# A change to a kernel

A Trainium2 kernel in Tile for eight cores. Each change is traced through the code before it is run; then its result is given, and at the end why.

## The inputs

From the reference program:

~~~python
kernel_name = 'mk_recurrent_d1_jaxref_r8_56355d'
~~~

The reference program's inputs, by name, type and shape, before any split over the cores:

~~~text
L0_attn_x: bfloat16 [4, 1024, 256]
L0_attn_w_q: bfloat16 [256, 256]
L0_attn_w_k: bfloat16 [256, 64]
L0_attn_w_v: bfloat16 [256, 64]
L0_attn_w_o: bfloat16 [256, 256]
L0_attn_attn_norm_w: bfloat16 [256]
L0_attn_moe_norm_w: bfloat16 [256]
L0_attn_gate_w: bfloat16 [256, 8]
L0_attn_w1: bfloat16 [8, 256, 128]
L0_attn_w3: bfloat16 [8, 256, 128]
L0_attn_w2: bfloat16 [8, 128, 256]
L0_ffn_gate_w: bfloat16 [704, 256]
L0_ffn_up_w: bfloat16 [704, 256]
L0_ffn_down_w: bfloat16 [256, 704]
L0_ffn_gate_s: bfloat16 [704]
L0_ffn_up_s: bfloat16 [704]
L0_ffn_down_s: bfloat16 [256]
~~~

## The kernel

This version passes the check below.

~~~python
from contextlib import ExitStack
import numpy as np
import concourse.bass as bass
import concourse.tile as tile
from concourse import mybir
from concourse.masks import make_identity
F32 = mybir.dt.float32
BF = mybir.dt.bfloat16
FP = mybir.dt.float16
FR = mybir.dt.float32r
AF = mybir.ActivationFunctionType
ALU = mybir.AluOpType
AX = mybir.AxisListType
ET = mybir.EngineType
EPS = 1e-5
NEG = -30000.0
def input_shard_spec():
    return {}
def _tables():
    half = 8
    inv = 1.0 / (10000.0 ** (np.arange(half, dtype=np.float64) / half))
    part = np.arange(128)
    a, i64 = part % 2, part // 2
    par = np.stack([a, 1 - a])
    posk = 128 * np.arange(8)[None, None, :] + (2 * i64 + par)[:, :, None]
    posq = 256 * np.arange(4)[None, None, :] + 2 * part[None, :, None] + np.arange(2)[:, None, None]
    def cs(pos, scale):
        ang = pos[..., None].astype(np.float32) * inv.astype(np.float32)
        c, s = np.cos(ang.astype(np.float64)) * scale, np.sin(ang.astype(np.float64)) * scale
        cc = np.repeat(c, 2, axis=-1)
        ss = np.stack([-s, s], axis=-1).reshape(cc.shape)
        return cc, ss
    kc, ks = cs(posk, 1.0)
    qc, qs = cs(posq, 0.25)
    mrow = -1.5 * np.sqrt(np.log(1.0 + posq))
    mask = np.where((2 * i64 + par)[:, :, None] > 2 * np.arange(64)[None, None, :] + np.arange(2)[:, None, None], NEG, 0.0)
    tab = np.concatenate([kc.reshape(2, 128, 128), ks.reshape(2, 128, 128), qc.reshape(2, 128, 64), qs.reshape(2, 128, 64), mrow, mask], 2)
    return tab.astype(np.float32)
def _tables_full():
    inv = (1.0 / (10000.0 ** (np.arange(8, dtype=np.float64) / 8))).astype(np.float32)
    ang = np.arange(1024, dtype=np.float32)[:, None] * inv[None, :]
    c, s = np.cos(ang.astype(np.float64)), np.sin(ang.astype(np.float64))
    rope = np.concatenate([np.repeat(c, 2, axis=-1), np.stack([-s, s], axis=-1).reshape(1024, 16)], 1)
    mask = np.where(np.arange(-1024, 1024)[None, :] > np.arange(128)[:, None], -1e30, 0.0)
    return rope.astype(np.float32), mask.astype(np.float32)
def kernel(tc, ins, outs):
    nc = tc.nc
    out = outs[0]
    V, S, G, PE = nc.vector, nc.scalar, nc.gpsimd, nc.tensor
    tab_d = nc.inline_tensor(_tables(), name="tabs")
    rope_np, fmask_np = _tables_full()
    rope_d = nc.inline_tensor(rope_np, name="rope_full")
    fmask_d = nc.inline_tensor(fmask_np, name="mask_full")
    x = ins["L0_attn_x"]
    with (
        tc.sbuf_pool(name="cst", bufs=1) as cst,
        tc.sbuf_pool(name="wk", bufs=2) as wk,
        tc.psum_pool(name="pss", bufs=2) as pss,
        tc.psum_pool(name="pso", bufs=1) as pso,
        tc.psum_pool(name="psm", bufs=3) as psm,
    ):
        wq = cst.tile([128, 2, 384], BF, name="wq")
        S.dma_start(out=wq[:, :, 256:320], in_=ins["L0_attn_w_k"].rearrange("(c d) n -> d c n", d=128))
        S.dma_start(out=wq[:, :, 320:384], in_=ins["L0_attn_w_v"].rearrange("(c d) n -> d c n", d=128))
        S.dma_start(out=wq[:, :, 0:256], in_=ins["L0_attn_w_q"].rearrange("(c d) n -> d c n", d=128))
        nwT = cst.tile([128, 2, 2], BF, name="nwT")
        S.dma_start(out=nwT[:, 0], in_=ins["L0_attn_attn_norm_w"][:].rearrange("(c d) -> d c", d=128))
        pid = nc.sync.partition_id()
        p_sp = pid % 2
        xb = x[bass.ds(pid // 2, 1), :, :].rearrange("b (j i p) d -> i (b j) p d", i=128, p=2)
        xs = cst.tile([128, 2, 4, 256], BF, name="xs")
        tab = cst.tile([128, 452], F32, name="tab_s")
        for j0, j1 in ((0, 1), (1, 4)):
            for a in range(2):
                nc.sync.dma_start(out=xs[:, a, j0:j1], in_=xb[:, j0:j1, bass.ds(p_sp if a == 0 else 1 - p_sp, 1), :].rearrange("i j a d -> i j (a d)"))
        nc.sync.dma_start(out=tab[:], in_=tab_d[bass.ds(p_sp, 1), :, :].rearrange("a p f -> (a p) f"))
        tabk_c = tab[:, 0:128].rearrange("p (b f) -> p b f", b=8)
        tabk_s = tab[:, 128:256].rearrange("p (b f t) -> p b f t", b=8, t=2)
        maskf = tab[:, 388:452]
        sc_b = cst.tile([128, 2, 6], BF, name="sc_b")
        dsB = cst.tile([128, 256], BF, name="dsB")
        nc.sync.dma_start(out=dsB[:], in_=ins["L0_ffn_down_s"][:].partition_broadcast(128))
        for n, nm in enumerate(("L0_ffn_gate_s", "L0_ffn_up_s")):
            nc.sync.dma_start(out=sc_b[:, n, 0:5], in_=ins[nm][0:640].rearrange("(k p) -> p k", p=128))
            nc.sync.dma_start(out=sc_b[:, n, 5:6], in_=ins[nm][576:704].rearrange("(k p) -> p k", p=128))
        gT = cst.tile([128, 2, 2, 704], BF, name="gT")
        dT = cst.tile([128, 6, 256], BF, name="dT")
        for n, nm in enumerate(("L0_ffn_gate_w", "L0_ffn_up_w")):
            for c in range(2):
                nc.sync.dma_start_transpose(gT[:, n, c, :], ins[nm][:, c * 128:(c + 1) * 128])
        for k in range(6):
            i0 = min(128 * k, 576)
            nc.sync.dma_start_transpose(dT[:, k, :], ins["L0_ffn_down_w"][:, i0:i0 + 128])
        wo = cst.tile([128, 2, 256], BF, name="wo")
        nc.sync.dma_start(out=wo[:], in_=ins["L0_attn_w_o"].rearrange("(c d) n -> d c n", d=128))
        gw = cst.tile([128, 2, 8], BF, name="gw")
        nc.sync.dma_start(out=gw[:], in_=ins["L0_attn_gate_w"].rearrange("(c d) n -> d c n", d=128))
        nc.sync.dma_start(out=nwT[:, 1], in_=ins["L0_attn_moe_norm_w"][:].rearrange("(c d) -> d c", d=128))
        w1 = cst.tile([128, 2, 8, 128], BF, name="w1")
        w3 = cst.tile([128, 2, 8, 128], BF, name="w3")
        w2 = cst.tile([128, 8, 256], BF, name="w2")
        for c in range(2):
            nc.sync.dma_start(out=w1[:, c], in_=ins["L0_attn_w1"][:, c * 128:(c + 1) * 128, :].rearrange("e d i -> d e i"))
            nc.sync.dma_start(out=w3[:, c], in_=ins["L0_attn_w3"][:, c * 128:(c + 1) * 128, :].rearrange("e d i -> d e i"))
        nc.sync.dma_start(out=w2[:], in_=ins["L0_attn_w2"].rearrange("e i d -> i e d"))
        epsb = cst.tile([128, 2], F32, name="epsb")
        V.memset(epsb[:, 0:1], EPS)
        V.memset(epsb[:, 1:2], EPS * EPS)
        dum = cst.tile([128, 2], F32, name="dum")
        S.activation(dum[:, 0:1], epsb[:, 0:1], AF.Sqrt)
        mhalf = cst.tile([128, 1], F32, name="mhalf")
        G.memset(mhalf[:], -0.5)
        identf = cst.tile([128, 128], F32, name="identf")
        make_identity(nc, identf[:])
        identh = cst.tile([128, 128], FP, name="identh")
        G.tensor_copy(identh[:], identf[:])
        ident = cst.tile([128, 128], BF, name="ident")
        G.tensor_copy(ident[:], identf[:])
        zero = cst.tile([128, 512], BF, name="zero")
        V.memset(zero[:], 0.0)
        Kp = cst.tile([128, 8, 4, 64], FP, name="Kp")
        V.memset(Kp[:, :, :, 48:64].bitcast(mybir.dt.uint16), 0x3C00)
        Qp = cst.tile([128, 4, 16, 64], FP, name="Qp")
        G.memset(Qp[:, :, :, 48:64], 0.0)
        Va = cst.tile([128, 8, 4, 32], FP, name="Va")
        G.memset(Va[:, :, :, 17:32], 0.0)
        G.memset(Va[:, :, :, 16:17], 1.0)
        wr = cst.tile([128, 2, 384], FR, name="wr")
        S.copy(wr[:, :, 256:384], wq[:, :, 256:384])
        for c in range(2):
            for gp in range(2):
                S.copy(wr[:, c, 128 * gp:128 * gp + 128].rearrange("p (r g f) -> p r g f", r=4, g=2),
                       wq[:, c, 128 * gp:128 * gp + 128].rearrange("p (g r f) -> p r g f", r=4, g=2))
        nwf = cst.tile([128, 2, 2], F32, name="nwf")
        V.tensor_copy(nwf[:, 0], nwT[:, 0])
        xnT = cst.tile([128, 2, 4, 128, 2], FR, name="xnT")
        xoT = cst.tile([128, 2, 4, 128], FP, name="xoT")
        xno = cst.tile([128, 4, 256], FP, name="xno")
        KT = [cst.tile([128, 2, 8, 128], FP, name=f"KT{gg}") for gg in range(2)]
        for gg in range(2):
            G.memset(KT[gg][64 - 64 * gg:128 - 64 * gg], 0.0)
        QT = cst.tile([128, 2, 4, 4, 128], FP, name="QT")
        gff = cst.tile([128, 4, 256], BF, name="gff")
        hd = cst.tile([128, 6, 512], BF, name="hd")
        maskb = cst.tile([128, 64], BF, name="maskb")
        scf = cst.tile([128, 2, 6], F32, name="scf")
        sch = cst.tile([128, 6], F32, name="sch")
        scp = cst.tile([128, 6], F32, name="scp")
        mine = [cst.tile([128, 256], BF, name=f"mine{j}") for j in range(4)]
        rzs = cst.tile([128, 4, 16], F32, name="rzs")
        okm = cst.tile([128, 16], BF, name="okm")
        G.memset(okm[:], 0.0)
        oks = cst.tile([128, 8, 16], BF, name="oks")
        ones = cst.tile([128, 1], BF, name="ones")
        G.memset(ones[:], 1.0)
        every = [cst.tile([128, 8, 256], BF, name=f"every{j}") for j in range(4)]
        lnst = {}
        def stats(t0, t1):
            n = t1 - t0
            st = cst.tile([128, 2, n, 6], F32, name=f"st{t0}")
            mv = cst.tile([128, 2, n, 2], F32, name=f"mv{t0}")
            for u in range(n):
                for a in range(2):
                    V.bn_stats(st[:, a, u], xs[:, a, t0 + u])
                    V.bn_aggr(mv[:, a, u], st[:, a, u])
            sd = cst.tile([128, 3, n], F32, name=f"sd{t0}")
            rr = cst.tile([128, 3, n], F32, name=f"rr{t0}")
            nb = cst.tile([128, n], F32, name=f"nb{t0}")
            def finish():
                if t0 < 2:
                    S.activation(sd[:, 0:2], mv[:, :, :, 1], AF.Sqrt, bias=epsb[:, 1:2], scale=1.0 + EPS)
                    S.activation(sd[:, 2], mv[:, 0, :, 1], AF.Sqrt, bias=epsb[:, 0:1])
                    if t0 == 1:
                        S.activation(dum[:, 1:2], sd[:, 0, 0:1], AF.Exp)
                    yield
                    V.reciprocal(rr[:], sd[:])
                else:
                    G.tensor_scalar(sd[:, 0:2], mv[:, :, :, 1], 1.0 + EPS, EPS * EPS, ALU.mult, ALU.add)
                    G.tensor_scalar(sd[:, 2], mv[:, 0, :, 1], EPS, 0.0, ALU.add, ALU.add)
                    G.tensor_tensor(rr[:], sd[:], mhalf[:].unsqueeze(2).to_broadcast([128, 3, n]), ALU.pow)
                    yield
                for u in range(n):
                    V.tensor_scalar(nb[:, u:u + 1], mv[:, 0, u, 0:1], rr[:, 2, u:u + 1], -1.0, ALU.mult, ALU.mult)
                    lnst[t0 + u] = (mv[:, :, u], rr[:, :, u], nb[:, u:u + 1])
                yield
            return finish()
        def center(j):
            mv, rr, nb = lnst[j]
            xc = wk.tile([128, 2, 256], F32, name="xc")
            for a in range(2):
                V.tensor_scalar(xc[:, a], xs[:, a, j], mv[:, a, 0:1], rr[:, a:a + 1], ALU.subtract, ALU.mult)
            return xc
        heavy = [False]
        def prep(j, xc, pre=False):
            for _ in (0,):
                pTs = []
                big = pss.tile([128, 2, 512], F32, name="sp") if pre else None
                for c in range(2):
                    pT = big[:, c, 0:256].rearrange("p (a i) -> p a i", a=2) if pre else psm.tile([128, 2, 128], F32, name="pT", tag="m")
                    for a in range(2):
                        PE.transpose(pT[:, a], xc[:, a, c * 128:(c + 1) * 128], identf[:])
                    pTs.append(pT)
                yield
                if j == 2:
                    yield
                    yield
                for c in range(2):
                    S.activation(xnT[:, c, j].rearrange("p i a -> p a i"), pTs[c][:] if not pre else pTs[c], AF.Copy, scale=nwf[:, 0, c:c + 1])
                yield
            b0 = 2 * j
            pk = psm.tile([128, 2, 128], F32, name="pk", tag="m")
            for hh in range(2):
                for c in range(2):
                    PE.matmul(pk[:, hh], xnT[:, c, j, 64 * hh:64 * hh + 64].rearrange("p i a -> p (i a)"), wr[:, c, 256:384], start=c == 0, stop=c == 1)
            pq = psm.tile([128, 256], F32, name="pq", tag="m")
            for c in range(2):
                PE.matmul(pq[:], xnT[:, c, j, :, 0], wr[:, c, 0:256], start=c == 0, stop=c == 1)
            yield
            heavy[0] = not pre
            def krope():
                k1 = wk.tile([128, 2, 4, 16], F32, name="k1")
                k2 = wk.tile([128, 2, 4, 8, 2], F32, name="k2")
                k3 = wk.tile([128, 2, 4, 16], F32, name="k3")
                V.tensor_tensor(k1[:], pk[:, :, 0:64].rearrange("p h (g f) -> p h g f", g=4),
                                tabk_c[:, b0:b0 + 2].unsqueeze(2).to_broadcast([128, 2, 4, 16]), ALU.mult)
                kv = pk[:, :, 0:64].rearrange("p h (g f t) -> p h g f t", g=4, t=2)
                for t in range(2):
                    V.tensor_tensor(k2[:, :, :, :, t], kv[:, :, :, :, 1 - t],
                                    tabk_s[:, b0:b0 + 2, :, t].unsqueeze(2).to_broadcast([128, 2, 4, 8]), ALU.mult)
                V.tensor_tensor(k3[:], k1[:], k2[:].rearrange("p h g f t -> p h g (f t)"), ALU.add)
                kp = Kp[:, b0:b0 + 2].rearrange("p b g s -> p (b g) s")
                k3v = k3[:].rearrange("p h g f -> p (h g) f")
                G.tensor_copy(kp[:, :, 0:16], k3v)
                V.tensor_copy(kp[:, :, 32:48], k3v)
                V.tensor_tensor(kp[:, :, 16:32], k3v, kp[:, :, 32:48], ALU.subtract)
                (S.copy if j == 0 else V.tensor_copy)(Va[:, b0:b0 + 2, :, 0:16], pk[:, :, 64:128].rearrange("p h (g f) -> p h g f", g=4))
            qc = tab[:, 256 + 16 * j:272 + 16 * j]
            qs = tab[:, 320 + 16 * j:336 + 16 * j].rearrange("p (f t) -> p f t", t=2)
            q1 = wk.tile([128, 16, 16], F32, name="q1")
            q2 = wk.tile([128, 16, 8, 2], F32, name="q2")
            q3 = wk.tile([128, 16, 16], F32, name="q3")
            qp = Qp[:, j]
            def qrope():
                V.tensor_tensor(q1[:], pq[:].rearrange("p (h f) -> p h f", h=16), qc.unsqueeze(1).to_broadcast([128, 16, 16]), ALU.mult)
                qv = pq[:].rearrange("p (h f t) -> p h f t", h=16, t=2)
                for t in range(2):
                    V.tensor_tensor(q2[:, :, :, t], qv[:, :, :, 1 - t], qs[:, :, t].unsqueeze(1).to_broadcast([128, 16, 8]), ALU.mult)
            def qslots():
                (G if j == 3 else V).tensor_tensor(q3[:], q1[:], q2[:].rearrange("p h f t -> p h (f t)"), ALU.add)
                (S.copy if pre else G.tensor_copy)(qp[:, :, 0:32].rearrange("p h (u f) -> p h u f", u=2), q3[:].unsqueeze(2).to_broadcast([128, 16, 2, 16]))
            def qbound():
                l1 = wk.tile([128, 16], F32, name="l1")
                V.tensor_reduce(l1[:], q3[:], axis=AX.X, op=ALU.add, apply_absolute_value=True)
                V.tensor_scalar(qp[:, :, 48], l1[:], tab[:, 384 + j:385 + j], None, ALU.mult)
                (G if j == 3 else V).tensor_tensor(qp[:, :, 32:48], q3[:], qp[:, :, 0:16], ALU.subtract)
            def ktrans():
                if j == 0:
                    pkt = pss.tile([128, 2, 1024], FP, name="sp0", tag="sp")[:, 0, 0:512].rearrange("p (g h i) -> p g h i", g=2, h=2)
                else:
                    pkt = psm.tile([128, 2, 2, 128], FP, name="pkt", tag="m")[:]
                for hh in range(2):
                    for gp in range(2):
                        PE.transpose(pkt[:, gp, hh], Kp[:, b0 + hh, 2 * gp:2 * gp + 2].rearrange("p g s -> p (g s)"), identh[:])
                yield
                for gg in range(2):
                    (S.copy if j == 0 else V.tensor_copy)(KT[gg][64 * gg:64 * gg + 64, :, b0:b0 + 2, :], pkt[64 * gg:64 * gg + 64])
                yield
            def qtrans():
                pqt = psm.tile([128, 2, 4, 128], FP, name="pqt", tag="m")
                for gp in range(2):
                    for r in range(4):
                        PE.transpose(pqt[:, gp, r], Qp[:, j, 8 * gp + 2 * r:8 * gp + 2 * r + 2].rearrange("p g s -> p (g s)"), identh[:])
                yield
                if j == 0:
                    V.tensor_copy(QT[:, 0, j], pqt[:, 0])
                    S.copy(QT[:, 1, j], pqt[:, 1])
                else:
                    V.tensor_copy(QT[:, :, j], pqt[:])
                yield
            if j == 1:
                qrope()
                yield
                qslots()
                qbound()
                krope()
                yield
                yield from qtrans()
                yield from ktrans()
                return
            krope()
            qrope()
            qslots()
            if not pre:
                yield
                yield
            qbound()
            heavy[0] = False
            yield
            yield from ktrans()
            yield from qtrans()
        def own(j):
            mv, rr, nb = lnst[j]
            if j == 0:
                S.activation(xno[:, j], xs[:, 0, j], AF.Identity, bias=nb, scale=rr[:, 2:3])
            else:
                V.tensor_scalar(xno[:, j], xs[:, 0, j], mv[:, 0, 0:1], rr[:, 2:3], ALU.subtract, ALU.mult)
        def ownT(jj):
            pX = psm.tile([128, 2, 2, 128], FP, name="pX", tag="m")
            for u in range(2):
                for c in range(2):
                    PE.transpose(pX[:, c, u], xno[:, 2 * jj + u, c * 128:(c + 1) * 128], identh[:])
            yield
            S.copy(xoT[:, :, 2 * jj:2 * jj + 2], pX[:])
            yield
        def ffn_scales():
            G.tensor_copy(nwf[:, 1], nwT[:, 1])
            G.tensor_copy(scf[:], sc_b[:])
            G.tensor_scalar(sch[:], scf[:, 0], 0.5, 0.0, ALU.mult, ALU.add)
            G.tensor_tensor(scp[:], sch[:], scf[:, 1], ALU.mult)
            G.memset(scp[0:64, 5:6], 0.0)
            G.tensor_scalar(dsB[:], dsB[:], 0.5, 0.0, ALU.mult, ALU.add)
        def ffn_scale_down(k):
            G.tensor_tensor(dT[:, k], dT[:, k], dsB[:], ALU.mult)
        early = [False]
        def ffn_hidden(k):
            i0 = min(128 * k, 576)
            pg = psm.tile([128, 512], F32, name="pg", tag="m")
            for c in range(2):
                PE.matmul(pg[:], gT[:, 0, c, i0:i0 + 128], xoT[:, c].rearrange("p j i -> p (j i)"), start=c == 0, stop=c == 1)
            yield
            th = wk.tile([128, 512], BF, name="thf")
            S.activation(th[:], pg[:], AF.Tanh, scale=sch[:, k:k + 1])
            sg = wk.tile([128, 512], BF, name="sg")
            V.scalar_tensor_tensor(sg[:], th[:], 1.0, pg[:], ALU.add, ALU.mult)
            early[0] = False
            yield
            pu = psm.tile([128, 512], F32, name="pu", tag="m")
            for c in range(2):
                PE.matmul(pu[:], gT[:, 1, c, i0:i0 + 128], xoT[:, c].rearrange("p j i -> p (j i)"), start=c == 0, stop=c == 1)
            yield
            V.scalar_tensor_tensor(hd[:, k, :], pu[:], scp[:, k:k + 1], sg[:], ALU.mult, ALU.mult)
            early[0] = k < 5
            yield
        def ffn_out(j):
            py = psm.tile([128, 256], F32, name="py", tag="m")
            for k in range(6):
                PE.matmul(py[:], hd[:, k, j * 128:(j + 1) * 128], dT[:, k], start=k == 0, stop=k == 5)
            yield
            th = wk.tile([128, 256], BF, name="thg")
            S.activation(th[:], py[:], AF.Tanh)
            V.scalar_tensor_tensor(gff[:, j], th[:], 1.0, py[:], ALU.add, ALU.mult)
            yield
        units = [(j, b, gp) for j in range(4) for b in range(2 * j + 2) for gp in range(2)]
        sps, Os, aos = {}, {}, {}
        def geom(n):
            j, b, gp = units[n]
            lo = 64 if b == 2 * j + 1 else 0
            return j, b, gp, lo, 128 - lo
        def scores(n):
            if n >= len(units):
                return
            j, b, gp, lo, w = geom(n)
            sp = sps[n] if n in sps else pss.tile([128, 2, 512], F32, name="sp")
            diag = b >= 2 * j
            for gg in range(2):
                PE.matmul(sp[:, gg, 0:4 * w], KT[gg][:, gp, b, :], QT[:, gp, j, :, lo:128], start=True, stop=not diag)
            if diag:
                for gg in range(2):
                    PE.matmul(sp[:, gg, 0:4 * w].rearrange("p (r q) -> p r q", r=4)[:, :, 0:64], ident[:],
                              maskb[:].unsqueeze(1).to_broadcast([128, 4, 64]), start=False, stop=True)
            sps[n] = sp
        def expo(n):
            j, b, gp, lo, w = geom(n)
            pt = wk.tile([128, 2, 512], BF, name="pt", bufs=4)
            S.activation(pt[:, :, 0:4 * w], sps.pop(n)[:, :, 0:4 * w], AF.Exp)
            return pt
        def pv(n, pts):
            j, b, gp, lo, w = geom(n)
            if b == 0:
                Os[j] = pso.tile([128, 4, 128], F32, name="O")
            for g in range(4):
                PE.matmul(Os[j][32 * g:32 * g + 32, :, lo:128], Va[:, b, g, :], pts[g // 2][:, g % 2, 0:4 * w].rearrange("p (r q) -> p r q", r=4),
                          start=b == 0, stop=b == 2 * j + 1, tile_position=(0, 32 * g))
        def finalize(j):
            ot = wk.tile([128, 4, 128], F32, name="ot")
            if j == 3:
                S.copy(ot[:, 0:2], Os[j][:, 0:2])
                V.tensor_copy(ot[:, 2:4], Os[j][:, 2:4])
            else:
                S.copy(ot[:], Os[j][:])
            aos[j] = ot
        def gap():
            yield
            yield
        def post(j, narrow=False, tail=False):
            yield from post_tile(None, xno[:, j], gff[:, j], xs[:, 0, j], mine[j][:], j, narrow, tail)
        def post_tile(ao, xn, gf, xr, dst, j=None, narrow=False, tail=False):
            if tail:
                both0 = pss.tile([128, 2, 512], F32, name="sp")
            def fill(n):
                if tail:
                    for i in range(n):
                        PE.matmul(both0[:, i % 2, :], zero[:, 0:128], zero[:], start=True, stop=True)
            fill(3)
            if ao is None:
                pao = psm.tile([128, 4, 4, 32], F32, name="pao", tag="m")
                for r in range(4):
                    PE.transpose(pao[:, r].rearrange("p g f -> p (g f)"), aos[j][:, r], identf[:])
                fill(3)
                yield
                rz = rzs[:, j].rearrange("p (a b) -> p a b", a=4)
                V.reciprocal(rz, pao[:, :, :, 16])
                ao = wk.tile([128, 16, 16], FP, name="ao")
                V.tensor_tensor(ao[:].rearrange("p (g r) f -> p r g f", g=4), pao[:, :, :, 0:16], rz.unsqueeze(3).to_broadcast([128, 4, 4, 16]), ALU.mult)
                yield
            pat = psm.tile([128, 2, 128], FP, name="pat", tag="m")
            for c in range(2):
                PE.transpose(pat[:, c], ao[:].rearrange("p h f -> p (h f)")[:, c * 128:(c + 1) * 128], identh[:])
            fill(2)
            yield
            aoT = wk.tile([128, 2, 128], FP, name="aoT")
            V.tensor_copy(aoT[:], pat[:])
            yield
            po = psm.tile([128, 256], F32, name="po", tag="m")
            for c in range(2):
                PE.matmul(po[:], aoT[:, c], wo[:, c], start=c == 0, stop=c == 1)
            fill(9)
            yield
            s1 = wk.tile([128, 256], F32, name="s1")
            V.tensor_tensor(s1[:], po[:], xn, ALU.add)
            if tail:
                clip = wk.tile([128, 64], F32, name="clip")
                V.tensor_scalar(clip[:], rzs[:].rearrange("p a b -> p (a b)"), 1e-30, 1e30, ALU.max, ALU.min)
                V.tensor_tensor(clip[:], clip[:], rzs[:].rearrange("p a b -> p (a b)"), ALU.is_equal)
                V.tensor_reduce(okm[:, 0:1], clip[:], axis=AX.X, op=ALU.min)
            if j in (1, 2):
                yield
                yield
            sq = wk.tile([128, 256], BF, name="sq")
            ss = wk.tile([128, 1], F32, name="ss")
            S.activation(sq[:], s1[:], AF.Square, accum_out=ss[:])
            yield
            yield
            rstd = wk.tile([128, 1], F32, name="rstd")
            ms = wk.tile([128, 1], F32, name="ms")
            V.tensor_scalar(ms[:], ss[:], 1.0 / 256, EPS, ALU.mult, ALU.add)
            G.tensor_tensor(rstd[:], ms[:], mhalf[:], ALU.pow)
            hm = wk.tile([128, 256], FP, name="hm")
            V.tensor_scalar(hm[:], s1[:], rstd[:], None, ALU.mult)
            if tail:
                send_flag()
            base = wk.tile([128, 256], F32, name="base")
            def make_base():
                G.tensor_tensor(base[:], s1[:], gf, ALU.mult)
                G.tensor_tensor(base[:], base[:], xr, ALU.add)
            if tail:
                make_base()
            yield
            pht = psm.tile([128, 2, 128], FP, name="pht", tag="m")
            for c in range(2):
                PE.transpose(pht[:, c], hm[:, c * 128:(c + 1) * 128], identh[:])
            yield
            hmT = wk.tile([128, 2, 128], FP, name="hmT")
            for c in range(2):
                V.tensor_scalar(hmT[:, c], pht[:, c], nwf[:, 1, c:c + 1], None, ALU.mult)
            yield
            hT = wk.tile([128, 8, 128], BF, name="hT")
            cw = wk.tile([128, 8], BF, name="cw")
            def proj(w, hh, dst):
                for e4 in range(4):
                    for c in range(2):
                        PE.matmul(dst[:, e4], w[:, c, hh * 4 + e4], hmT[:, c], start=c == 0, stop=c == 1)
            def gu(hh):
                pg = psm.tile([128, 4, 128], F32, name="pg2", tag="m")
                pu = psm.tile([128, 4, 128], F32, name="pu2", tag="m")
                proj(w1, hh, pg)
                proj(w3, hh, pu)
                return pg, pu
            def silu(pg):
                sg = wk.tile([128, 4, 128], BF, name="sg2")
                if tail:
                    S.activation(sg[:], pg[:], AF.Silu)
                else:
                    th2 = wk.tile([128, 4, 128], BF, name="th2")
                    S.activation(th2[:], pg[:], AF.Tanh, scale=0.5)
                    V.scalar_tensor_tensor(sg[:], th2[:], 1.0, pg[:], ALU.add, ALU.mult)
                return sg
            def mul(sg, pu):
                su = wk.tile([128, 4, 128], BF, name="su2")
                V.tensor_tensor(su[:], pu[:], sg[:], ALU.mult)
                return su
            def act(pg, pu):
                return mul(silu(pg), pu)
            def cmat(hh):
                pc = psm.tile([128, 4, 128], F32, name="pc2", tag="m")
                for e4 in range(4):
                    e = hh * 4 + e4
                    PE.matmul(pc[:, e4], cw[:, e:e + 1].to_broadcast([128, 128]), ident[:], start=True, stop=True)
                return pc
            pl = psm.tile([128, 8], F32, name="pl", tag="m")
            for c in range(2):
                PE.matmul(pl[:], hmT[:, c], gw[:, c], start=c == 0, stop=c == 1)
            if tail:
                pg0 = both0[:, 0].rearrange("p (e t) -> p e t", e=4)
                pu0 = pss.tile([128, 2, 512], F32, name="sp")[:, 0].rearrange("p (e t) -> p e t", e=4)
                pg1 = psm.tile([128, 4, 128], F32, name="pg2", tag="m")
                proj(w1, 0, pg0)
                proj(w3, 0, pu0)
                proj(w1, 1, pg1)
            elif not narrow:
                gu0 = gu(0)
            yield
            lg = wk.tile([128, 8], F32, name="lg")
            V.tensor_copy(lg[:], pl[:])
            mx = wk.tile([128, 8], F32, name="mx")
            V.max(mx[:], lg[:])
            nb_ = wk.tile([128, 1], F32, name="nb_")
            V.tensor_scalar(nb_[:], mx[:, 0:1], mx[:, 1:2], -0.5, ALU.add, ALU.mult)
            ge = wk.tile([128, 8], F32, name="ge")
            V.tensor_scalar(ge[:], lg[:], mx[:, 1:2], 0.5 if tail else 0.25, ALU.is_ge, ALU.mult)
            th = wk.tile([128, 8], F32, name="th")
            def weights():
                S.activation(th[:], lg[:], AF.Tanh, bias=nb_[:])
                V.scalar_tensor_tensor(cw[:], th[:], 1.0, ge[:], ALU.add, ALU.mult)
            if narrow:
                yield
                gu0 = gu(0)
                yield
                weights()
            if tail:
                sg0 = silu(pg0)
                weights()
                pc0 = cmat(0)
                pu1 = psm.tile([128, 4, 128], F32, name="pu2", tag="m")
                proj(w3, 1, pu1)
                sg1 = silu(pg1)
                su0 = mul(sg0, pu0)
                V.tensor_tensor(hT[:, 0:4], pc0[:], su0[:], ALU.mult)
                pc1 = cmat(1)
                pcs = wk.tile([128, 4, 128], BF, name="pcs")
                S.copy(pcs[:], pc1[:])
                su1 = mul(sg1, pu1)
                V.tensor_tensor(hT[:, 4:8], pcs[:], su1[:], ALU.mult)
            else:
                su0 = act(*gu0)
                yield
                gu1 = gu(1)
                yield
                if not narrow:
                    weights()
                su1 = act(*gu1)
                yield
                pc = [cmat(hh) for hh in range(2)]
                yield
                for hh, su in enumerate((su0, su1)):
                    V.tensor_tensor(hT[:, 4 * hh:4 * hh + 4], pc[hh][:], su[:], ALU.mult)
                make_base()
            yield
            py = psm.tile([128, 256], F32, name="py2", tag="m")
            for e in range(8):
                PE.matmul(py[:], hT[:, e], w2[:, e], start=e == 0, stop=e == 7)
            yield
            s2 = wk.tile([128, 256], F32, name="s2")
            V.tensor_tensor(s2[:], py[:], gf, ALU.mult)
            (V if tail else G).tensor_tensor(dst, s2[:], base[:], ALU.add)
            yield
        with ExitStack() as es:
            es.enter_context(tc.manual_schedule(engines={ET.PE, ET.Activation, ET.DVE, ET.Pool}))
            def chain(*gens):
                for g in gens:
                    yield from (g() if callable(g) else g)
            def run(g, parts):
                for _ in range(parts):
                    next(g, None)
            warm = pss.tile([128, 2, 512], F32, name="sp")
            for n in range(10):
                PE.matmul(warm[:, n % 2, 0:240], zero[:, 0:128], zero[:, 0:240], start=True, stop=True)
            def keep_warm(n):
                for i in range(n):
                    PE.matmul(sps[0][:, i % 2, :], zero[:, 0:128], zero[:], start=True, stop=True)
            fin0 = stats(0, 1)
            run(fin0, 2)
            p0 = prep(0, center(0), pre=True)
            run(p0, 1)
            fin1 = stats(1, 2)
            run(p0, 1)
            run(fin1, 1)
            fin2 = stats(2, 3)
            run(fin2, 1)
            G.tensor_copy(maskb[:], maskf)
            run(p0, 1)
            run(fin1, 1)
            p1 = prep(1, center(1), pre=True)
            run(p1, 2)
            sps[0] = pss.tile([128, 2, 512], F32, name="sp")
            keep_warm(3)
            run(p0, 2)
            run(p1, 1)
            run(p0, 1)
            run(p1, 1)
            keep_warm(1)
            run(p0, 2)
            scores(0)
            run(p1, 1)
            scores(1)
            run(fin2, 1)
            ffn_scales()
            cc = flag = okinc = None
            def send(j):
                nonlocal cc
                if cc is None:
                    cc = es.enter_context(tc.collective(replica_groups=[list(range(8))], shared_outs=[e[:] for e in every] + [oks[:]], sems=5))
                inc = cc.remote_dma_broadcast_einops(every[j][:], mine[j][:], remote_sem=cc.sems[j], repeat="R p f -> S p R f")
                if j == 3:
                    load_flag()
                cc.wait_inc(cc.sems[j], inc, acquire=[every[j][:]])
                for b in range(4):
                    nc.sync.dma_start(out=out[b, 256 * j:256 * j + 256, :].rearrange("(i p) d -> i p d", p=2), in_=every[j][:, 2 * b:2 * b + 2])
            def send_flag():
                nonlocal okinc
                okinc = cc.remote_dma_broadcast_einops(oks[:], okm[:], remote_sem=cc.sems[4], repeat="R p f -> S p R f")
            def load_flag():
                nonlocal flag
                cc.wait_inc(cc.sems[4], okinc, acquire=[oks[:]])
                okb = wk.tile([128, 1], BF, name="okb")
                V.tensor_reduce(okb[:], oks[:, :, 0], axis=AX.X, op=ALU.min)
                pcount = psm.tile([128, 1], F32, name="pcount", tag="m")
                PE.matmul(pcount[0:1, :], okb[:], ones[:], start=True, stop=True)
                bad = cst.tile([128, 1], mybir.dt.int32, name="bad")
                V.tensor_scalar(bad[0:1, :], pcount[0:1, :], 127.5, None, ALU.is_lt)
                flag = nc.values_load(bad[0:1, 0:1])
            def sends(j):
                send(j)
                yield
                yield
            cur = [0]
            early[0] = False
            def hold(n):
                while cur[0] < n:
                    yield
            laneA = chain(p1, lambda: prep(2, xcs[2]), lambda: prep(3, xcs[3]),
                          lambda: post(0, True), lambda: sends(0), lambda: post(1, True), lambda: sends(1))
            laneB = chain(ownT(0), ownT(1), *[f for k in range(6) for f in ((lambda k=k: ffn_hidden(k)),)], *[(lambda j=j: ffn_out(j)) for j in range(4)], lambda: hold(26), lambda: post(2, True), lambda: sends(2))
            pts = []
            xcs = {}
            fin = None
            next(laneA)
            for n in range(len(units)):
                cur[0] = n
                pts.append(expo(n))
                if fin is not None:
                    finalize(fin)
                    fin = None
                if n == 2:
                    fin3 = stats(3, 4)
                    run(fin3, 1)
                if n == 5:
                    run(fin3, 1)
                if n in (0, 1, 3, 5):
                    own({0: 0, 1: 1, 3: 2, 5: 3}[n])
                if n == 0:
                    scores(2)
                run(laneA, 1)
                if n == 0:
                    xcs[2] = center(2)
                if n >= 5:
                    run(laneB, 1)
                if n == 6:
                    xcs[3] = center(3)
                ahead = early[0] and not heavy[0]
                if ahead:
                    run(laneB, 1)
                if n:
                    scores(n + 2)
                j, b, gp, lo, w = geom(n)
                if gp == 1:
                    pv(n, pts[-2:])
                    if b == 2 * j + 1:
                        fin = j
                run(laneA, 1)
                if n >= 4 and not ahead:
                    run(laneB, 1)
                if 6 <= n < 12:
                    ffn_scale_down(n - 6)
            finalize(3)
            S.activation(dum[:, 1:2], epsb[:, 0:1], AF.Silu)
            p3 = post(3, tail=True)
            more = True
            while more:
                a1 = next(p3, 1)
                a2 = next(laneA, 1)
                a3 = next(laneB, 1)
                more = not (a1 and a2 and a3)
            send(3)
        with tc.If(flag != 0), tc.sbuf_pool(name="slow", bufs=1) as sl:
            kT = sl.tile([16, 4, 1024], F32, name="kT")
            Vb = sl.tile([128, 8, 64], F32, name="Vb")
            def norm(xt):
                st = sl.tile([128, 6], F32, name="st_s")
                mv = sl.tile([128, 2], F32, name="mv_s")
                V.bn_stats(st[:], xt)
                V.bn_aggr(mv[:], st[:])
                sd = sl.tile([128, 2], F32, name="sd_s")
                S.activation(sd[:, 0:1], mv[:, 1:2], AF.Sqrt, bias=epsb[:, 1:2], scale=1.0 + EPS)
                S.activation(sd[:, 1:2], mv[:, 1:2], AF.Sqrt, bias=epsb[:, 0:1])
                rr = sl.tile([128, 2], F32, name="rr_s")
                V.reciprocal(rr[:], sd[:])
                xc = sl.tile([128, 256], F32, name="xc_s")
                V.tensor_scalar(xc[:], xt, mv[:, 0:1], rr[:, 0:1], ALU.subtract, ALU.mult)
                xT = sl.tile([128, 2, 128], FR, name="xT_s")
                pT = psm.tile([128, 2, 128], F32, name="pT_s", tag="m")
                for c in range(2):
                    PE.transpose(pT[:, c], xc[:, c * 128:(c + 1) * 128], identf[:])
                for c in range(2):
                    V.tensor_scalar(xT[:, c], pT[:, c], nwf[:, 0, c:c + 1], None, ALU.mult)
                return xT, mv, rr
            def rope(o, p, tb, nh):
                t1 = sl.tile([128, 16, 16], F32, name="t1_s")
                t2 = sl.tile([128, 16, 8, 2], F32, name="t2_s")
                V.tensor_tensor(t1[:, 0:nh], p.rearrange("p (h f) -> p h f", h=nh), tb[:, 0:16].unsqueeze(1).to_broadcast([128, nh, 16]), ALU.mult)
                pv_ = p.rearrange("p (h f t) -> p h f t", h=nh, t=2)
                sn = tb[:, 16:32].rearrange("p (f t) -> p f t", t=2)
                for t in range(2):
                    V.tensor_tensor(t2[:, 0:nh, :, t], pv_[:, :, :, 1 - t], sn[:, :, t].unsqueeze(1).to_broadcast([128, nh, 8]), ALU.mult)
                V.tensor_tensor(o, t1[:, 0:nh], t2[:, 0:nh].rearrange("p h f t -> p h (f t)"), ALU.add)
            with tc.For_i(0, 4) as b:
                with tc.For_i(0, 8) as k:
                    xt = sl.tile([128, 256], BF, name="xt")
                    nc.sync.dma_start(out=xt[:], in_=x[bass.ds(b, 1), bass.ds(k * 128, 128), :].rearrange("b p d -> (b p) d"))
                    xT, _, _ = norm(xt[:])
                    pk = psm.tile([128, 128], F32, name="pk_s", tag="m")
                    for c in range(2):
                        PE.matmul(pk[:], xT[:, c], wr[:, c, 256:384], start=c == 0, stop=c == 1)
                    kr = sl.tile([128, 4, 16], F32, name="kr_s")
                    rq = sl.tile([128, 32], F32, name="rq")
                    nc.sync.dma_start(out=rq[:], in_=rope_d[bass.ds(k * 128, 128), :])
                    rope(kr[:], pk[:, 0:64], rq, 4)
                    V.tensor_copy(Vb[:, bass.ds(k, 1)], pk[:, 64:128].unsqueeze(1))
                    pt_ = psm.tile([16, 4, 128], F32, name="pt_s", tag="m")
                    for g in range(4):
                        PE.transpose(pt_[:, g], kr[:, g], identf[:])
                    V.tensor_copy(kT[:, :, bass.ds(k * 128, 128)], pt_[:])
                with tc.For_i(0, 8) as t:
                    xt = sl.tile([128, 256], BF, name="xt")
                    nc.sync.dma_start(out=xt[:], in_=x[bass.ds(b, 1), bass.ds(t * 128, 128), :].rearrange("b p d -> (b p) d"))
                    rq = sl.tile([128, 32], F32, name="rq")
                    nc.sync.dma_start(out=rq[:], in_=rope_d[bass.ds(t * 128, 128), :])
                    fm = sl.tile([128, 1024], F32, name="fm")
                    nc.sync.dma_start(out=fm[:], in_=fmask_d[:, bass.ds(1024 - t * 128, 1024)])
                    xT, mv, rr = norm(xt[:])
                    xn = sl.tile([128, 256], FP, name="xn_s")
                    V.tensor_scalar(xn[:], xt[:], mv[:, 0:1], rr[:, 1:2], ALU.subtract, ALU.mult)
                    pq = psm.tile([128, 256], F32, name="pq_s", tag="m")
                    for c in range(2):
                        PE.matmul(pq[:], xT[:, c], wr[:, c, 0:256], start=c == 0, stop=c == 1)
                    qr = sl.tile([128, 16, 16], F32, name="qr_s", tag="xc_s")
                    rope(qr[:], pq[:], rq, 16)
                    qT = sl.tile([16, 16, 128], F32, name="qT_s")
                    for h4 in range(4):
                        pt_ = psm.tile([16, 4, 128], F32, name="pt_s", tag="m")
                        for u in range(4):
                            PE.transpose(pt_[:, u], qr[:, 8 * (h4 // 2) + 2 * u + h4 % 2], identf[:])
                        V.tensor_copy(qT[:, 4 * h4:4 * h4 + 4], pt_[:])
                    ao = sl.tile([128, 16, 16], FP, name="ao_s")
                    with tc.For_i(0, 4) as g, tc.For_i(0, 4) as u:
                        h = g * 4 + u
                        sp = pss.tile([128, 2, 512], F32, name="sp")
                        qh = sl.tile([16, 128], F32, name="qh")
                        V.tensor_copy(qh[:], qT[:, bass.ds(h, 1)].rearrange("p a q -> p (a q)"))
                        for w in range(2):
                            PE.matmul(sp[:, w], qh[:], kT[:, bass.ds(g, 1), 512 * w:512 * w + 512].rearrange("p a k -> p (a k)"), start=True, stop=True)
                        sm = sl.tile([128, 1024], F32, name="sm")
                        V.tensor_tensor(sm[:], sp[:].rearrange("p u k -> p (u k)"), fm[:], ALU.add)
                        mx = sl.tile([128, 1], F32, name="mx_s")
                        V.tensor_reduce(mx[:], sm[:], axis=AX.X, op=ALU.max)
                        V.tensor_scalar(mx[:], mx[:], -0.25, None, ALU.mult)
                        zs = sl.tile([128, 1], F32, name="zs")
                        S.activation(sm[:], sm[:], AF.Exp, bias=mx[:], scale=0.25, accum_out=zs[:])
                        pT2 = sl.tile([128, 8, 128], F32, name="pT2")
                        for w in range(2):
                            ptt = psm.tile([128, 4, 128], F32, name="ptt", tag="m")
                            for v in range(4):
                                k = 4 * w + v
                                PE.transpose(ptt[:, v], sm[:, k * 128:(k + 1) * 128], identf[:])
                            V.tensor_copy(pT2[:, 4 * w:4 * w + 4], ptt[:])
                        poh = psm.tile([128, 16], F32, name="poh", tag="m")
                        for k in range(8):
                            PE.matmul(poh[:], pT2[:, k], Vb[:, k, bass.ds(g * 16, 16)], start=k == 0, stop=k == 7)
                        V.reciprocal(zs[:], zs[:])
                        V.tensor_scalar(ao[:, bass.ds(h, 1)], poh[:].unsqueeze(1), zs[:], None, ALU.mult)
                    pX = psm.tile([128, 2, 128], FP, name="pX_s", tag="m")
                    for c in range(2):
                        PE.transpose(pX[:, c], xn[:, c * 128:(c + 1) * 128], identh[:])
                    xnTs = sl.tile([128, 2, 128], FP, name="xnT_s")
                    V.tensor_copy(xnTs[:], pX[:])
                    hds = sl.tile([128, 6, 128], BF, name="hd_s")
                    for k in range(6):
                        i0 = min(128 * k, 576)
                        pgu = [psm.tile([128, 128], F32, name="pgu_s", tag="m") for _ in range(2)]
                        for n in range(2):
                            for c in range(2):
                                PE.matmul(pgu[n][:], gT[:, n, c, i0:i0 + 128], xnTs[:, c], start=c == 0, stop=c == 1)
                        th = sl.tile([128, 128], BF, name="th_s")
                        S.activation(th[:], pgu[0][:], AF.Tanh, scale=sch[:, k:k + 1])
                        sg = sl.tile([128, 128], BF, name="sg_s")
                        V.scalar_tensor_tensor(sg[:], th[:], 1.0, pgu[0][:], ALU.add, ALU.mult)
                        V.scalar_tensor_tensor(hds[:, k], pgu[1][:], scp[:, k:k + 1], sg[:], ALU.mult, ALU.mult)
                    py = psm.tile([128, 256], F32, name="py_s", tag="m")
                    for k in range(6):
                        PE.matmul(py[:], hds[:, k], dT[:, k], start=k == 0, stop=k == 5)
                    thg = sl.tile([128, 256], BF, name="thg_s")
                    S.activation(thg[:], py[:], AF.Tanh)
                    gfs = sl.tile([128, 256], BF, name="gf_s")
                    V.scalar_tensor_tensor(gfs[:], thg[:], 1.0, py[:], ALU.add, ALU.mult)
                    res = sl.tile([128, 256], BF, name="res_s")
                    for _ in post_tile(ao, xn[:], gfs[:], xt[:], res[:]):
                        pass
                    nc.sync.dma_start(out=out[bass.ds(b, 1), bass.ds(t * 128, 128), :].rearrange("b p d -> (b p) d"), in_=res[:])
~~~

## The check

Each version is built for the chip and then run in the instruction-level simulator with its race detector on. The run must end, and the outputs must be finite and agree with the reference within bounds. A version can fail by a data race, a semaphore race, a deadlock, NaN or inf, wrong values, a read of memory that it has not written, or a refusal by the build. The simulator fills memory that was never written with NaN and refuses most reads of bytes that still belong to an earlier tile. Tile gives a tile its slot at its first write; tiles of one tag take their slots in the order in which the code first writes them, while other ready work may be reordered; a deadlock over slots is found when the kernel is built.

## Change 1, to the kernel above

~~~diff
--- before.py
+++ after.py
@@ -640,7 +640,7 @@
                     yield
             laneA = chain(p1, lambda: prep(2, xcs[2]), lambda: prep(3, xcs[3]),
                           lambda: post(0, True), lambda: sends(0), lambda: post(1, True), lambda: sends(1))
-            laneB = chain(ownT(0), ownT(1), *[f for k in range(6) for f in ((lambda k=k: ffn_hidden(k)),)], *[(lambda j=j: ffn_out(j)) for j in range(4)], lambda: hold(26), lambda: post(2, True), lambda: sends(2))
+            laneB = chain(ownT(0), ownT(1), *[f for k in range(6) for f in ((lambda k=k: ffn_hidden(k)),)], *[(lambda j=j: ffn_out(j)) for j in range(4)], lambda: hold(25), lambda: post(2, True), lambda: sends(2))
             pts = []
             xcs = {}
             fin = None
~~~

### Trace

1. There is one hunk: in `laneB`, `hold(26)` becomes `hold(25)`. No operand, shape or semaphore call is edited. What moves is the point where `post(2, True)` starts emitting, and with it the interleaving with `laneA` of the tiles of `psm` tag "m" (3 slots) and of the `wk` tiles (bufs=2).

2. Is `aos[2]` ready at 25? The unit counts are 4, 8, 12 and 16 for j=0..3, so j=2 ends at n=23, where `fin = j` is set. `finalize(2)` runs near the top of n=24, so `aos[2]` exists. For `gff[2]`: laneB yields 4 (ownT) + 24 (ffn_hidden) + 8 (ffn_out) = 36 times. It takes one step at n=4 and two per n afterwards, because an `ahead` step replaces the late one. The 36th yield falls at n=22, first step, and the lane then waits in `hold`. Data readiness closes. `hold(25)` lets the first post(2) segment run at n=25, first step.

3. Position of laneA. p1 has 9 yields; five are taken before the lane and one by `next(laneA)`, leaving 3. prep(2) has 12, prep(3) has 10, post(0) has 20 (no `if j in (1, 2)` yields) and sends(0) has 2, a total of 47. laneA steps twice per n from n=0, so segment k of post(1) is step 47+k. Segment 4 is step 51, which is n=25, first step.

4. Segments of a narrow post with j in (1,2): 1 pao, 2 ao, 3 pat, 4 aoT, 5 po, 6 s1, 7 empty, 8 sq, 9 empty, 10 hm, 11 pht, 12 hmT, 13 pl, 14 lg, 15 `gu(0)`, 16 `weights()` and `su0 = act(*gu0)`, 17 `gu(1)`, 18 `su1`, 19 both `cmat`, 20 the `hT` products, 21 py, 22 s2. With A for post(1) and B for post(2), the order is now A4 B1 A5 B2 ..., that is A(k+3) then B(k). Before the edit it was A(k+5) then B(k).

5. Does tag "m" overrun? A15 with B's pht makes 3 live tiles. A17 with B's pl makes 3. After B15 holds pg and pu, A19 wants two pc tiles, which makes 4. The second pc matmul waits on PE for B's pg or pu to be released. Their readers are B16's ACT tanh and DVE `scalar_tensor_tensor`/`tensor_tensor`. Those sit on other queues and need only PE work issued before A19, so this alone is a stall, provided B16 can run.

6. Can B16 run? Its last instruction is in `mul`: `su = wk.tile([128, 4, 128], BF, name="su2")`, written by `V.tensor_tensor(su[:], pu[:], sg[:], ALU.mult)`. The pool is `tc.sbuf_pool(name="wk", bufs=2)`, so "su2" has two slots. post(0) has finished with its pair by step 45. A16 writes su0 of post(1) and A18 writes su1, which takes both slots. Their only reader is A20: `V.tensor_tensor(hT[:, 4 * hh:4 * hh + 4], pc[hh][:], su[:], ALU.mult)`. A16 is step 63 (n=31 first), A18 step 65 (n=32 first), A19 step 66 (n=32 second), A20 step 67 (n=33 first). B16 is the sixteenth laneB step from n=25, which is n=32 second. B16 is therefore emitted after A18 and before A20.

7. Can DVE run A20 ahead of B16? `tc.manual_schedule(engines={ET.PE, ET.Activation, ET.DVE, ET.Pool})` names DVE, so its instructions keep the emitted order, and the Trainium skill also gives VectorE a strict FIFO queue. B16's `su` write on DVE needs a slot that is free only after A20's product, and A20 stands behind B16 on the same queue. That is a cycle. It also keeps B's pu unreleased, because the blocked multiply is pu's reader.

8. Did the old order avoid this? With `hold(26)` the sequence is A19 B14, A20 B15, A21 B16: both su2 tiles of post(1) are read at A20 before B16 writes. The two-step shift crosses exactly that point. Tag "m" also stayed within 3 there: A19's two pc tiles met only B's pl.

9. Other places: `cw`, `hT`, `lg`, `ge` and `hmT` are taken once per post, so two interleaved posts fit two slots. `sg2` and `th2` are consumed within their own segment. sends(1) still precedes sends(2).

10. Forecast: the DVE write of post(2)'s first `su2` waits for the release of post(1)'s `su2`, whose reader follows it on DVE. This holds on every schedule and is a slot deadlock, met when the kernel is built, before any value or race can be checked.

Verdict before the run: it deadlocks (chance of passing: 4 in 100).

### Result

The version deadlocked.

~~~text
concourse.bass_interp.DeadlockException: Deadlock detected!
Tile su2_1239 (needed by I-1240, InstTensorTensor from kernel.py::490) is waiting for a slot of tag 'su2' (without tag= or offset=, a tile's tag is its name) of pool 'wk' (bufs=2); all of that tag's slots are held by su2_1153, su2_1200.
Tile pg2_1247 (needed by I-1249, InstMatmult from kernel.py::472) is waiting for a slot of tag 'm' of pool 'psm' (bufs=3); all of that tag's slots are held by pc2_1223, pc2_1228, pu2_1203.
If the tiles on a line above must be live at the same time, raise bufs= for their tag or give some of them another tag.
Core 0, ins I-1243, InstTensorTensor from kernel.py::556 deadlocked waiting for instruction I-1240, InstTensorTensor from kernel.py::490 to start in instruction I-1243
Core 0, ins I-1244, InstTensorTensor from kernel.py::556 deadlocked waiting for instruction I-1243, InstTensorTensor from kernel.py::556 to start in instruction I-1244
Core 0, ins I-1250, InstMatmult from kernel.py::472 deadlocked waiting for instruction I-1249, InstMatmult from kernel.py::472 to start in instruction I-1250
Core 0, ins I-1251, InstMatmult from kernel.py::472 deadlocked waiting for instruction I-1250, InstMatmult from kernel.py::472 to start in instruction I-1251
Core 0, ins I-1254, InstMatmult from kernel.py::472 deadlocked waiting for instruction I-1250, InstMatmult f
~~~

## Trying a fix

Steps 6 and 7 found it: su2_1239 is post(2)'s first product, su2_1153 and su2_1200 are post(1)'s pair; pg2_1247's wait follows from the same block. The cut message adds no other cause. Post(2) needs slots of its own; tag "pcs", idle until the tail, has two of that shape.

~~~diff
--- before.py
+++ after.py
@@ -487,5 +487,5 @@
                 return sg
             def mul(sg, pu):
-                su = wk.tile([128, 4, 128], BF, name="su2")
+                su = wk.tile([128, 4, 128], BF, name="su2", tag="pcs" if j == 2 else "su2")
                 V.tensor_tensor(su[:], pu[:], sg[:], ALU.mult)
                 return su
~~~

The B16 multiply finds a free slot, so DVE reaches the A20 products and both pc2 slots are released for post(2)'s next pg2 and pu2. The tail's pcs comes after post(2)'s products at n=34, so its slot is free by then. SBUF does not grow, which matters because by count little of it is left. The remaining risk is a second wait on tag "m", where the recount finds none that closes a cycle. Chance of passing: 90 in 100.

The patched version passed the check.

The run confirms that the separate slots break the cycle and that no second wait on tag "m" closes one; the patched version was not run on a chip. The patch cures the fault, keeps `hold(25)` and gives up no overlap that the change sought. The SBUF count was not tested.

## Why change 1 failed

The deciding rule is in the code: `tc.manual_schedule` lists `ET.DVE`, so the `hT` products stay behind the multiply emitted before them, and that multiply needs the slot that the first product would free. Two slots of `wk` suffice only while both products of one post are read before the other post writes its first. Before the change `hold(26)` kept a lead of five segments, and that order protected the tag.

On a chip. The build stops while the instructions are being ordered, so no program exists and nothing reaches a chip.

The trace in hindsight. The forecast of a deadlock was right. Steps 6 and 7 decided it. Step 5 held in calling the overrun of tag "m" only a stall on its own: the failing run gave both `pc2` tiles of post(1) their slots, and the patched version, which keeps the same order of the lanes and changes only the tag of post(2)'s products, passes. No step rested on left-out lines.

To carry over. When a change shifts one generator lane against another under `tc.manual_schedule`, list the tiles of each shared tag that live across segments, and check that every write needing a recycled slot is emitted after the last read of the tile it replaces on the same in-order engine. Where that read is on another engine, check that neither it nor anything it waits for stands behind the write.
